# A change to a kernel

A Trainium2 kernel in raw Bass. Each change is traced through the code before it is run; then its result is given, and at the end why.

## The inputs

The reference program's inputs, by name, type and shape:

~~~text
x: float32 [4, 256, 256]
fside_BxSxS_0: float32 [4, 256, 256]
cond_512: float32 [4, 64]
L0_cond_w: float32 [256]
L0_cond_u: float32 [256]
L0_attn_W: float32 [256, 256]
L0_attn_g1: float32 [16]
L0_attn_g2: float32 [16]
L0_attn_g3: float32 [16]
L0_cond2_w: float32 [256]
L0_cond2_u: float32 [256]
L0_ffn_weight: bfloat16 [256, 256]
L0_ffn_bias: bfloat16 [256]
L1_cond_w: float32 [256]
L1_cond_u: float32 [256]
L1_attn_w_q: float32 [256, 256]
L1_attn_w_k: float32 [256, 256]
L1_attn_w_v: float32 [256, 256]
L1_attn_w_o: float32 [256, 256]
L1_cond2_w: float32 [256]
L1_cond2_u: float32 [256]
L1_ffn_w1: float32 [1024, 256]
L1_ffn_w2: float32 [256, 1024]
~~~

## The kernel

This version passes the check below. Parts that the changes do not touch are left out, as marked.

~~~python
from contextlib import ExitStack
import numpy as np
import concourse.bass as bass
from concourse import mybir
ALU = mybir.AluOpType
ACT = mybir.ActivationFunctionType
AX = mybir.AxisListType.X
F32 = mybir.dt.float32
BF16 = mybir.dt.bfloat16
F16 = mybir.dt.float16
UP = 1024.0
FP8 = mybir.dt.float8e4
P = 128
B, T, C = 4, 256, 256
HALF = C // P
TT = T // P
SEG = HALF * T
N = B * SEG
H, D = 16, 16
SLOT = 32
CH = 4
PAIRS = H // 2
LAYERS = 4
HID = 4 * C
EXP30 = float(np.exp(np.float32(30.0)))
ROUND = 12582912.0
EPS_RMS = float(np.finfo(np.float32).eps)
EPS_Q8 = 1e-6
EPS_BIT = 1e-5
BLOCKED = -1e30
QSCALE = float(D) ** -0.5
LOADS = ["ld_k0", "ld_k1", "ld_k2", "ld_k3", "ld_x0", "ld_x1", "ld_x2", "ld_x3", "ld_vec", "ld_cond",
         "ld_ident", "ld_attn0p", "ld_gains", "ld_gcol", "ld_attn0", "ld_ffn0", "ld_attn1", "ld_rope", "ld_w1", "ld_w2"]
STEPS = [
# ... lines 35 to 46 left out
    "wabs_done", "wsum_done", "wscale_done", "wround_done", "wq_done", "tok_done", "x3_done", "xqb_done",
    "xqtr_done", "xqT_done", "po1_free", "g3tr_done", "g3_done", "hid_done", "relu_done", "rowscale_done", "sqr_done", "hq_done", "hqtr_done",
    "hqT_done", "ffn1_done", "res_done", "stored0", "stored1",
]
def build(nc, xT_d, kT_d, vec_d, cond_d, gains_d, gcol_d, attn0_d, attn0p_d, ffn0_d, bias0_d, attn1_d, w1_d, w2_d,
          ident_d, rope_d, out_d):
    ctx = ExitStack()
    with ctx:
        def sb(name, shape, dt=F32):
            return ctx.enter_context(nc.sbuf_tensor(name, shape, dt))
        S = {n: ctx.enter_context(nc.semaphore(n)) for n in LOADS + STEPS}
# ... lines 58 to 62 left out
        G = [sb(f"G{l}", [P, N]) for l in range(LAYERS)]
        RING = 3
        DT = [sb(f"DT{i}", [P, SEG + 8]) for i in range(2)]
# ... lines 66 to 98 left out
        WIDE = 3 * D
        kv = kpf[:, 0:2 * TT * H * WIDE].rearrange("p (n r s) -> p n r s", n=2, s=WIDE)
        TP = [sb(f"TP{i}", [P, CH, T]) for i in range(4)]
        E = sb("E", [P, 6, 2, 2 * T])
# ... lines 103 to 115 left out
        wsc = cond[:, 2, 16:24]
        fs = cond[:, 0:2, :].rearrange("p n (a b c) -> p (n a) b c", a=2, b=16)
        def f16(i, half):
            return TP[i][:].rearrange("p c t -> p (c t)").bitcast(F16)[:, half * CH * T:(half + 1) * CH * T] \
                .rearrange("p (c t) -> p c t", c=CH)
# ... lines 121 to 144 left out
        hrelu = [fwd[:, 1 + i].rearrange("p n c -> p (n c)") for i in range(2)]
        hsq = [ek[:, SEG:3 * SEG], mid[:, 1].rearrange("p n c -> p (n c)")]
        hqb = [kT[:, i * HID // 2:(i + 1) * HID // 2].bitcast(BF16) for i in range(2)]
        hqT = [kT[:, HID + i * HID // 2:HID + (i + 1) * HID // 2].bitcast(BF16) for i in range(2)]
        PS = ctx.enter_context(nc.psum_tensor("PS", [P, 4, 512], F32))
        PM = ctx.enter_context(nc.psum_tensor("PM", [P, 2, 512], F32))
        PO = ctx.enter_context(nc.psum_tensor("PO", [P, 2, 512], F32))
        def seg(b, lo=0, n=SEG):
            return slice(b * SEG + lo, b * SEG + lo + n)
        def wkv_at(n):
            return n // B, n % B, n % RING
        RAMP = 2
        BEFORE = 3 * B - 1
        FILL = (2, 2, 1, 2, 1, 2, 2, 1)
        PART_AT = {}
        for at in range(B * PAIRS):
            for _ in range(FILL[at % PAIRS]):
                n, part = divmod(len(PART_AT), 5)
                if n + RAMP < BEFORE:
                    PART_AT[n + RAMP, part] = at
        LATE = {BEFORE + 1: (0, 0, 2, 6, 8), BEFORE + 2: (3, 4, 6, 9, 11),
                BEFORE + 3: (7, 8, 10, 13, 14), BEFORE + 4: (11, 12, 14, 17, 18)}
        PREP = {1: 1, 2: PAIRS, 3: 2 * PAIRS}
        def parts(p):
            return [key for key, at in PART_AT.items() if at == p]
        def steps0(p, part, lag):
            return [n for n in range(RAMP, BEFORE) if PART_AT[n, part] + lag == p]
        def steps1(p, i, lag=0):
            return [n for n, at in LATE.items() if at[i] + lag == p]
        def prep(p, lag):
            return [b for b, at in PREP.items() if at + lag == p]
        def added(n):
            return 16 * len([m for m in range(1, n + 1) if m % 2 == n % 2])
        SLOTS0 = B * PAIRS + 7
        TILES = B * TT
        LEAD = 4
        HID_AT = (17, 19, 25, 27, 33, 34, 39, 40)
        SQUARE_AT = (17, 19, 25, 27, 34, 34, 39, 40)
        TURN_AT = (21, 23, 29, 31, 36, 37, 41, 42)
        DOWN_AT = (22, 24, 30, 32, 38, 40, 42, 43)
        PROJ_AT = (13, 21, 29, 35)
        ROWS_AT = (15, 23, 31, 37)
        X_AT = (16, 24, 32, 38)
        G3_AT = (12, 20, 28, 30)
        TURNY_AT = (11, 19, 27, 34)
        QK_AT = (-PAIRS, -PAIRS, 0, 1, 7, 8, 15, 16)
        ROT_AT = (-PAIRS, -PAIRS, 0, 1, 8, 9, 16, 17)
        SLOTS1 = range(-PAIRS, DOWN_AT[-1] + 1)
        def max_bank(n):
            return 0 if n == 1 else 2
        def hid_bank(t):
            return 0 if t >= TILES - 4 and t % 2 else 2
        def tiles(table, p):
            return [t for t, at in enumerate(table) if at == p]
        def again_at(p):
            q, odd = divmod(p + 2, 2)
            return [] if odd or not 0 <= q < B * CH else [divmod(q, CH)]
        def turny_at(p):
            return tiles(TURNY_AT, p)
        def downs(p):
            return len([t for t in range(4) if DOWN_AT[t] < p])
        PO1, DOWN_USES = {}, {}
        for p in SLOTS1:
            for b in turny_at(p):
                PO1["rows", b] = len(PO1)
            for key in again_at(p):
                PO1[("again",) + key] = len(PO1)
            for t in tiles(TURN_AT, p):
                PO1["hidden", t] = len(PO1)
            for b in tiles(X_AT, p):
                PO1["x", b] = len(PO1)
            for t in tiles(DOWN_AT, p):
                DOWN_USES[t] = len(PO1)
        block = ctx.enter_context(nc.Block())
# ... lines 219 to 248 left out
        def _(pool):
            count = [0]
            def link(ins):
                count[0] += 1
                ins.then_inc(S["pool_chain"], 1)
                pool.wait_ge(S["pool_chain"], count[0])
            def add_mid(n):
                r, o = n % RING, n % 2
                pool.wait_ge(S["mv_done"], n + 1)
                pool.wait_ge(S["scan_done"], 4 * n + 2)
                nc.gpsimd.dma_start(fwd[:, r], mid[:, o], accum_op=ALU.add).then_inc(S[f"mid_added{o}"], 16)
            def add_back(n):
                r, o = n % RING, n % 2
                pool.wait_ge(S[f"mid_added{o}"], added(n))
                pool.wait_ge(S["scan_done"], 4 * n + 4)
                nc.gpsimd.dma_start(fwd[:, r], bwd[:, o], accum_op=ALU.add).then_inc(S[f"back_added{o}"], 16)
            nc.gpsimd.memset(lnmin[:], 2.0 ** -60).then_inc(S["ln_bias"], 1)
            nc.gpsimd.memset(epsc[:], EPS_RMS).then_inc(S["pads_set"], 1)
# ... lines 267 to 269 left out
            pool.wait_ge(S["cond_tanh"], 1)
            nc.gpsimd.tensor_scalar(fb[:], cth[:], 0.05, 0.45, ALU.mult, ALU.add).then_inc(S["decay_ready"], 1)
            link(nc.gpsimd.tensor_scalar(dtf[:], cth[:], 0.25, 0.75, ALU.mult, ALU.add))
            pool.wait_ge(S["decay_exp"], 2)
            for l in range(LAYERS):
# ... lines 275 to 298 left out
            for p in SLOTS1:
                for b in range(1, B):
# ... lines 301 to 305 left out
                    for u in range(TT):
                        pool.wait_ge(S["rope_done"], TT * b + u + 1)
                        for n, rows in enumerate((kq, kk)):
                            dst = kp[:, b % 2, rows, :][:, u * H:(u + 1) * H, 0:D]
                            nc.gpsimd.tensor_tensor(dst, rot1[u][:, n * H:(n + 1) * H, :],
                                                    rot2[u][:, n * H:(n + 1) * H, :],
                                                    ALU.add).then_inc(S["qkp_done"], 1)
                for n in steps1(p, 1):
                    add_mid(n)
# ... lines 315 to 317 left out
        def _(act):
            nc.scalar.preload_act_table_set("exp_and_others")
            def tanh(s, b):
                if s == 0:
                    act.wait_ge(S[f"ld_x{b}"], 16)
                else:
                    act.wait_ge(S["x_done"], B * (s - 1) + b + 1)
                if s == 1:
                    act.wait_ge(S["proj0_done"], b + 1)
                if s == 2:
                    act.wait_ge(S["xq8_done"], b + 1)
                if s == 3:
                    act.wait_ge(S["vproj_done"], b + 1)
                nc.scalar.activation(sg[:, seg(b)], xT[:, seg(b)], ACT.Tanh, scale=0.5).then_inc(S["tanh_done"], 1)
            def prepare(n):
                l, b, r = wkv_at(n)
# ... lines 334 to 337 left out
                for h in range(HALF):
                    nc.scalar.activation(mid[:, n % 2, 0, h * T:(h + 1) * T], kT[:, seg(b, h * T, T)], ACT.Exp,
                                         bias=vec[:, 1, l, h:h + 1]).then_inc(S["prep_done"], 1)
                if n == 0:
                    act.wait_ge(S["decay_ready"], 1 + LAYERS)
                if n >= 2:
                    act.wait_ge(S["scan_done"], 4 * (n - 1))
                nc.scalar.activation(DT[n % 2][:, 0:SEG].rearrange("p (h t) -> p h t", t=T)[:, :, 1:T],
                                     dec[:, l, b, :, None].broadcast_to([P, HALF, T - 1]),
                                     ACT.Copy).then_inc(S["prep_done"], 1)
            def wkv(n):
                l, b, r = wkv_at(n)
                if n == 0:
                    act.wait_ge(S["den_early"], 1)
                else:
                    act.wait_ge(S[f"back_added{n % 2}"], added(n))
                nc.scalar.activation(fwd[:, r, 0], fwd[:, r, 0], ACT.Ln, bias=lnmin[:]).then_inc(S["ln_done"], 1)
                act.wait_ge(S["ln_done"], n + 1)
                nc.scalar.activation(fwd[:, r, 0], fwd[:, r, 0], ACT.Exp, scale=-1.0).then_inc(S["rec_done"], 1)
            for b in range(B):
                act.wait_ge(S[f"ld_k{b}"], 16)
                nc.scalar.activation(ek[:, seg(b)], kT[:, seg(b)], ACT.Exp).then_inc(S["ek_raw"], 1)
                if b == 0:
                    act.wait_ge(S["ld_vec"], 16)
                    nc.scalar.activation(ew[:], vec[:, 0], ACT.Exp).then_inc(S["decay_exp"], 1)
                    act.wait_ge(S["decay_exp"], 1)
                    nc.scalar.activation(dw[:], ew[:], ACT.Exp, scale=-1.0).then_inc(S["decay_exp"], 1)
                    act.wait_ge(S["cond_sum"], 1)
                    nc.scalar.activation(cth[:], csum[:], ACT.Tanh, scale=0.5).then_inc(S["cond_tanh"], 1)
                    act.wait_ge(S["decay_edge"], 3)
                    prepare(0)
# ... lines 369 to 375 left out
            def square0(b):
                act.wait_ge(S["proj0_done"], b + 1)
                if b >= 1:
                    act.wait_ge(S["ss0_done"], b)
                nc.scalar.activation(sq, PM[:, 0, :], ACT.Square).then_inc(S["sq0_done"], 1)
            def rms(b):
                act.wait_ge(S["ss0_done"], b + 1)
                if b >= 1:
                    act.wait_ge(S["k0_done"], b)
                act.wait_ge(S["pads_set"], 1)
                nc.scalar.activation(rs[:], ss[:], ACT.Ln, scale=1.0 / D, bias=epsc[:]).then_inc(S["rs0_done"], 1)
                act.wait_ge(S["rs0_done"], 2 * b + 1)
                nc.scalar.activation(rs[:], rs[:], ACT.Exp, scale=-0.5).then_inc(S["rs0_done"], 1)
            def weight_abs(n):
                act.wait_ge(S[f"ld_w{n + 1}"], 16)
                nc.scalar.activation(wjunk, (w1f, w2f)[n], ACT.Abs,
                                     accum_out=wsc[:, n:n + 1]).then_inc(S["wabs_done"], 1)
            def weight_round(n):
                act.wait_ge(S["wscale_done"], 1)
                w = (w1f, w2f)[n]
                nc.scalar.activation(w, w, ACT.Copy, scale=wsc[:, 4 + n:5 + n],
                                     bias=ROUND).then_inc(S["wround_done"], 1)
            def kT_copy(b, k):
                act.wait_ge(S["ktr0_done"], HALF * b + k + 1)
                if b >= 2:
                    act.wait_ge(S["qk0_done"], PAIRS * (b - 2) + 4 * k + 4)
                rows = PM[:, k, :].rearrange("p (c t) -> p c t", t=T)
                nc.scalar.activation(khigh[b % 2][:, 2 * k:2 * k + 2], rows, ACT.Copy).then_inc(S["kT0_done"], 1)
                nc.scalar.activation(qhigh[b % 2][:, 2 * k:2 * k + 2], rows, ACT.Copy,
                                     scale=gq[:]).then_inc(S["kT0_done"], 1)
            def yT_copy(b, turned, used, done, scale=1.0):
                act.wait_ge(S[turned], b + 1)
                if b >= 1:
                    act.wait_ge(S[used], b)
                nc.scalar.activation(yT[:], PM[:, 1, :].rearrange("p (h t) -> p h t", h=HALF),
                                     ACT.Copy, scale=scale).then_inc(S[done], 1)
            def rows_copy(q, bank, ready, used, done):
                act.wait_ge(S[ready], q + 1)
                if q >= 2:
                    act.wait_ge(S[used], q - 1)
                nc.scalar.activation(yc[:, q % 2], PO[:, bank, 0:T], ACT.Copy).then_inc(S[done], 1)
            def turned_copy(o):
                act.wait_ge(S["pv2_done"], 2 * o + 2)
                if o >= 2:
                    act.wait_ge(S["out0_done"], o // 2)
                nc.scalar.activation(yB[:, o % 2], PO[:, 1, (o % 2) * T:(o % 2 + 1) * T],
                                     ACT.Copy, scale=gv[:]).then_inc(S["bc_done"], 1)
            square0(0)
            prepare(2)
            rms(0)
            weight_abs(0)
            act.wait_ge(S["gains_done"], 1)
            for k in range(HALF):
                kT_copy(0, k)
            for p in range(SLOTS0):
                b, j = divmod(p, PAIRS)
                if p < B * PAIRS:
                    act.wait_ge(S["qk0_done"], p + 1)
                    if p >= 6:
                        act.wait_ge(S["pv2_done"], (p - 6) // 2 + 1)
                    nc.scalar.activation(E[:, p % 6], PS[:, 2 * (p % 2):2 * (p % 2) + 2, :], ACT.Exp,
                                         bias=negc[:], scale=escale[:]).then_inc(S["e0_done"], 1)
                if p == 0:
                    weight_abs(1)
                if p == 1:
                    wkv(1)
                if j == 2 and 1 <= b <= B:
                    yT_copy(b - 1, "ytr0_done", "out0_done", "yT0_done", gv[:])
                if p % 2 == 0 and 0 <= p // 2 - 1 < B * CH:
                    rows_copy(p // 2 - 1, 0, "pv0_done", "turned0_done", "rows0_done")
                for bb in prep(p, 1):
                    square0(bb)
                for bb in prep(p, 3):
                    rms(bb)
                for bb in prep(p, 5):
                    kT_copy(bb, 0)
                for bb in prep(p, 7):
                    kT_copy(bb, 1)
                if p % 4 == 3 and p >= 7 and (p - 7) // 4 < B * HALF:
                    turned_copy((p - 7) // 4)
                for n in steps0(p, 4, 3):
                    wkv(n)
                for n in steps0(p, 0, -2):
                    prepare(n)
                if p in (3, 5):
                    weight_round((p - 3) // 2)
                if p == 28:
                    prepare(BEFORE)
                if p == 32:
                    for bb in range(B - 1):
                        tanh(1, bb)
            tanh(1, B - 1)
            for b in range(B):
                act.wait_ge(S["ffn0_done"], b + 1)
                nc.scalar.activation(y8[:, b], PS[:, b, :], ACT.Copy, scale=sc8[:, 5:6]).then_inc(S["y8_done"], 1)
                if b >= 1:
                    tanh(2, b - 1)
            tanh(2, B - 1)
            def hqT_copy(t):
                act.wait_ge(S["hqtr_done"], t + 1)
                if t >= 2:
                    act.wait_ge(S["ffn1_done"], t - 1)
                nc.scalar.activation(hqT[t % 2], PO[:, 1, :].bitcast(BF16), ACT.Copy,
                                     bias=-128.0).then_inc(S["po1_free"], 1)
            def square(t):
                act.wait_ge(S["relu_done"], t + 1)
                if t >= 2:
                    act.wait_ge(S["hq_done"], t - 1)
                nc.scalar.activation(hsq[t % 2], hrelu[t % 2], ACT.Square).then_inc(S["sqr_done"], 1)
            def tanh_rows(b):
                act.wait_ge(S["out1_done"], b + 1)
                nc.scalar.activation(sg[:, seg(b)], PM[:, 1, :], ACT.Tanh, scale=0.5).then_inc(S["tanh_done"], 1)
                nc.scalar.activation(x3tok[b], PM[:, 1, :].rearrange("p (u c) -> p u c", u=TT),
                                     ACT.Copy).then_inc(S["x3_done"], 1)
            def g3_copy(b):
                act.wait_ge(S["g3tr_done"], b + 1)
                nc.scalar.activation(G[3][:, seg(b)], PM[:, 0, :], ACT.Copy).then_inc(S["g3_done"], 1)
            def yT1_copy(b):
                act.wait_ge(S["ytr1_done"], b + 1)
                if b >= 1:
                    act.wait_ge(S["out1_done"], b)
                nc.scalar.activation(yT[:], PO[:, 1, :].rearrange("p (h t) -> p h t", h=HALF),
                                     ACT.Copy).then_inc(S["po1_free"], 1)
            def again_copy(b, c):
                act.wait_ge(S["qre_done"], CH * b + c + 1)
                if b >= 2:
                    act.wait_ge(S["s1_done"], 2 * PAIRS * (b - 1))
                nc.scalar.activation(qT1[b % 2][:, c, :], PO[:, 1, 0:T], ACT.Copy).then_inc(S["po1_free"], 1)
            def v1_copy(b):
                act.wait_ge(S["vproj_done"], b + 1)
                act.wait_ge(S["wq_done"], 2)
                if b >= 3:
                    act.wait_ge(S["pv1_done"], CH * (b - 2))
                nc.scalar.activation(vt[:, b % 3, :, 0:D], (PS[:, 3, :], PM[:, 0, :])[b > 0].rearrange("p (h d) -> p h d", d=D),
                                     ACT.Copy).then_inc(S["v1_done"], 1)
            def qTb_copy(b):
                act.wait_ge(S["qtr_done"], b + 1)
                if b >= 2:
                    act.wait_ge(S["mx_mm_done"], PAIRS * (b - 1))
                nc.scalar.activation(qTb[b % 2], PM[:].rearrange("p k (c t) -> p (k c) t", t=T),
                                     ACT.Copy).then_inc(S["qTb_done"], 1)
            def kT1_copy(b):
                act.wait_ge(S["ktr_done"], b + 1)
                if b >= 3:
                    act.wait_ge(S["s1_done"], 2 * PAIRS * (b - 2))
                if b >= 2:
                    act.wait_ge(S["mx_mm_done"], PAIRS * (b - 1))
                rows = (PS[:, 0:2], PM[:])[b > 0]
                if b >= 1:
                    nc.scalar.activation(kTb[b % 2], rows.rearrange("p k (c t) -> p (k c) t", t=T),
                                         ACT.Copy).then_inc(S["kTb_done"], 1)
                else:
                    act.wait_ge(S["kTb_done"], 1)
                nc.scalar.activation(kT1[b % 3][:], rows.rearrange("p k (c t) -> p (k c) t", t=T),
                                     ACT.Copy).then_inc(S["kT1_done"], 1)
            for p in SLOTS1:
                b, j = p // PAIRS, p % PAIRS
                if 0 <= p < B * PAIRS:
                    if p >= 4:
                        act.wait_ge(S["pv1_done"], (p - 4) // 2 + 1)
                    for i in range(2):
                        act.wait_ge(S["s1_done"], 2 * p + i + 1)
                        nc.scalar.activation(E[:, p % 4, i, 0:384], PS[:, i, 0:384], ACT.Exp,
                                             scale=QSCALE).then_inc(S["e1_done"], 1)
                for bb in turny_at(p):
                    yT1_copy(bb)
                for bb, c in again_at(p):
                    again_copy(bb, c)
                if p % 2 == 0 and 0 <= (p - 2) // 2 < B * CH:
                    rows_copy((p - 2) // 2, 0, "pv1_done", "turned1_done", "rows1_done")
                for t in tiles(TURN_AT, p):
                    hqT_copy(t)
                if j == 1 and b + 1 < B:
                    v1_copy(b + 1)
                if j == 2 and b + 1 < B:
                    qTb_copy(b + 1)
                if j == 3 and b + 1 < B:
                    kT1_copy(b + 1)
                for bb in tiles(G3_AT, p):
                    g3_copy(bb)
                for bb in tiles(PROJ_AT, p):
                    tanh_rows(bb)
                for t in tiles(SQUARE_AT, p):
                    square(t)
                for n in steps1(p, 0, -1):
                    prepare(n)
                for n in steps1(p, 3):
                    nc.scalar.preload_act_table_set("natural_log_exp_and_others")
                    if n == BEFORE + 1:
                        wkv(BEFORE)
                    wkv(n)
        @block.vector
        def _(dve):
            count = [0]
            def link(ins):
                count[0] += 1
                ins.then_inc(S["dve_chain"], 1)
                dve.wait_ge(S["dve_chain"], count[0])
            def gate(n):
                l, b, r = wkv_at(n)
                dve.wait_ge(S["rec_done"], n + 1)
                if n == 0:
                    dve.wait_ge(S["num_early"], 1)
                nc.vector.scalar_tensor_tensor(G[l][:, seg(b)], fwd[:, r, 0], 1e8, fwd[:, r, 1], ALU.min,
                                               ALU.mult).then_inc(S["gate_ready"], 1)
            def inputs(n):
                l, b, r = wkv_at(n)
                if l == 0:
                    dve.wait_ge(S["ek_raw"], b + 1)
                    dve.wait_ge(S["decay_ready"], 1)
                    link(nc.vector.tensor_scalar(ek[:, seg(b)], ek[:, seg(b)], EXP30, None, ALU.min))
                    nc.vector.scalar_tensor_tensor(ekv[:, seg(b)], kT[:, seg(b)], fb[:, b:b + 1], ek[:, seg(b)],
                                                   ALU.mult, ALU.mult).then_inc(S["ekv_done"], 1)
                dve.wait_ge(S["prep_done"], 3 * n + 2)
                nc.vector.tensor_scalar(mid[:, n % 2, 0], mid[:, n % 2, 0], EXP30, None,
                                        ALU.min).then_inc(S["m_done"], 1)
                dve.wait_ge(S["m_done"], n + 1)
                nc.vector.scalar_tensor_tensor(mid[:, n % 2, 1], kT[:, seg(b)], fb[:, b:b + 1], mid[:, n % 2, 0],
                                               ALU.mult, ALU.mult).then_inc(S["mv_done"], 1)
            def ahead(n, i):
                l, b, r = wkv_at(n)
                dve.wait_ge(S["prep_done"], 3 * n + 3)
                dve.wait_ge(S["ekv_done"], b + 1)
                if n >= RING:
                    dve.wait_ge(S["gate_ready"], n + 1 - RING)
                src = (ek, ekv)[i]
                nc.vector.tensor_tensor_scan(fwd[:, r, i], DT[n % 2][:, 0:SEG], src[:, seg(b)], 0.0, ALU.mult,
                                             ALU.add).then_inc(S["scan_done"], 1)
            def behind(n, i):
                l, b, r = wkv_at(n)
                if n >= 3:
                    dve.wait_ge(S[f"back_added{n % 2}"], added(n - 2))
                src = (ek, ekv)[i]
                nc.vector.tensor_tensor_scan(bwd[:, n % 2, i, 0:SEG - 1][:, ::-1], src[:, seg(b, 1, SEG - 1)][:, ::-1],
                                             DT[n % 2][:, 1:SEG][:, ::-1], 0.0, ALU.add,
                                             ALU.mult).then_inc(S["scan_done"], 1)
            def summed(n, i, done):
                dve.wait_ge(S["decay_edge"], 3)
                dve.wait_ge(S["scan_done"], 4 * n + 2 + 2 * i)
                link(nc.vector.tensor_tensor(fwd[:, n, i], fwd[:, n, i], bwd[:, n, i], ALU.add))
                dve.wait_ge(S["mv_done"], n + 1)
                nc.vector.tensor_tensor(fwd[:, n, i], fwd[:, n, i], mid[:, n, i], ALU.add).then_inc(S[done], 1)
            def gated(s, b):
                dve.wait_ge(S["tanh_done"], B * s + b + 1)
                dve.wait_ge(S["gate_ready"], B * s + b + 1)
                nc.vector.scalar_tensor_tensor(sg[:, seg(b)], sg[:, seg(b)], 1.0, G[s][:, seg(b)], ALU.add,
                                               ALU.mult).then_inc(S["a_done"], 1)
            def sums0(b):
                dve.wait_ge(S["sq0_done"], b + 1)
                nc.vector.tensor_reduce(ss[:], sq.rearrange("p (h d) -> p h d", d=D), AX,
                                        ALU.add).then_inc(S["ss0_done"], 1)
            def normed(b):
                dve.wait_ge(S["rs0_done"], 2 * b + 2)
                if b >= 2:
                    dve.wait_ge(S["ktr0_done"], HALF * (b - 1))
                    dve.wait_ge(S["pv0_done"], CH * (b - 1))
                for n in range(2):
                    ins = nc.vector.scalar_tensor_tensor(kv[:, b % 2, :, n * D:(n + 1) * D],
                                                         PM[:, 0, :].rearrange("p (h d) -> p h d", d=D), UP,
                                                         rs[:, :, None].broadcast_to([P, TT * H, D]),
                                                         ALU.mult, ALU.mult)
                ins.then_inc(S["k0_done"], 1)
            def low_parts(b, k):
                dve.wait_ge(S["kT0_done"], 2 * (HALF * b + k) + 2)
                rows, cs = PM[:, k, :].rearrange("p (c t) -> p c t", t=T), slice(2 * k, 2 * k + 2)
                nc.vector.scalar_tensor_tensor(khl[b % 2][:, cs], khigh[b % 2][:, cs], gcol[:, 2:3], rows, ALU.mult,
                                               ALU.add).then_inc(S["qT0_done"], 1)
                nc.vector.scalar_tensor_tensor(qlow[b % 2][:, cs], rows, gq[:], qhigh[b % 2][:, cs], ALU.mult,
                                               ALU.subtract).then_inc(S["qT0_done"], 1)
            def residual(done, n, s, b):
                dve.wait_ge(S[done], n)
                nc.vector.tensor_tensor(xT[:, seg(b)], PM[:, 1, :], xT[:, seg(b)], ALU.add).then_inc(S["x_done"], 1)
            dve.wait_ge(S["ld_cond"], 16)
            nc.vector.tensor_reduce(csum[:], cond[:], AX, ALU.add).then_inc(S["cond_sum"], 1)
            inputs(0)
            ahead(0, 0)
# ... lines 652 to 678 left out
            def links(q):
                b, c = divmod(q, CH)
                rows = PO[:, 0, T:2 * T].rearrange("p (u g e) -> p u g e", u=TT, g=4)
                rec = rrec[:, q % 4].rearrange("p g u -> p u g")
# ... lines 683 to 697 left out
            def weight_scale():
                dve.wait_ge(S["wsum_done"], 1)
                link(nc.vector.tensor_scalar(wsc[:, 2:4], PO[:, 1, 0:2], 1.0 / (HID * C), EPS_BIT, ALU.mult,
                                             ALU.max))
                link(nc.vector.reciprocal(wsc[:, 4:6], wsc[:, 2:4]))
                link(nc.vector.tensor_reduce(sc8[:, 2:3], PO[:, 1, P:2 * P], AX, ALU.max))
                link(nc.vector.tensor_scalar(sc8[:, 2:3], sc8[:, 2:3], EPS_Q8, None, ALU.max))
                link(nc.vector.reciprocal(sc8[:, 6:7], sc8[:, 2:3]))
                nc.vector.tensor_scalar(w8q[:], w8[:], sc8[:, 6:7], None, ALU.mult,
                                        saturate=False).then_inc(S["wscale_done"], 1)
            def weight_ternary(n):
                w, q = ((w1f, w1q), (w2f, w2q))[n]
                dve.wait_ge(S["wround_done"], n + 1)
                link(nc.vector.tensor_scalar(q, w, -ROUND, 1.0, ALU.add, ALU.min))
                nc.vector.tensor_scalar(q, q, -1.0, None, ALU.max).then_inc(S["wq_done"], 1)
            def largest(b):
                dve.wait_ge(S["a_done"], B + b + 1)
                link(nc.vector.tensor_reduce(pm[:, b:b + 1], sg[:, seg(b)], AX, ALU.max, apply_absolute_value=True))
            for p in range(SLOTS0):
                b, j = divmod(p, PAIRS)
                for bb in prep(p, 4):
                    normed(bb)
# ... lines 720 to 784 left out
            for b in range(B):
                dve.wait_ge(S["y8_done"], b + 1)
                for h in range(HALF):
                    link(nc.vector.tensor_scalar(y8[:, b, h * T:(h + 1) * T], y8[:, b, h * T:(h + 1) * T],
                                                 bias8[:, h:h + 1], None, ALU.add))
                nc.vector.tensor_tensor(xT[:, seg(b)], xT[:, seg(b)], y8[:, b], ALU.add).then_inc(S["x_done"], 1)
                if b == 1:
                    gated(2, 0)
            def rotary(b, u):
                ps = PM[:, u, :].rearrange("p (h d) -> p h d", d=D)
                swapped = PM[:, u, :].rearrange("p (h a e) -> p h a e", a=2, e=D // 2)[:, :, ::-1, :]
                dve.wait_ge(S["qkproj_done"], TT * b + u + 1)
                if b >= 1:
                    dve.wait_ge(S["qkp_done"], 2 * (TT * (b - 1) + u + 1))
                rows = 2 * H
                first = nc.vector.tensor_tensor(rot1[u], ps, rope[:, u, 0, None, :].broadcast_to([P, rows, D]), ALU.mult)
                sines = rope[:, u, 1, :].rearrange("p (a e) -> p a e", a=2)
                nc.vector.tensor_tensor(rot2[u].rearrange("p h (a e) -> p h a e", a=2), swapped,
                                        sines[:, None].broadcast_to([P, rows, 2, D // 2]),
                                        ALU.mult).then_inc(S["rope_done"], 1)
                link(first)
                if b == 0:
                    dve.wait_ge(S["rope_done"], u + 1)
                    dst = kp[:, 0].rearrange("p (n u h) s -> p n u h s", n=2, u=TT)[:, :, u, :, 0:D]
                    nc.vector.tensor_tensor(dst, rot1[u].rearrange("p (n h) d -> p n h d", n=2),
                                            rot2[u].rearrange("p (n h) d -> p n h d", n=2),
                                            ALU.add).then_inc(S["qkp_done"], 2)
            def negmax(n):
                b, j = divmod(n, PAIRS)
                dve.wait_ge(S["mx_mm_done"], n + 1)
                if j == 0:
                    dve.wait_ge(S["qtr_done"], b + 1)
                for u, (lo, hi) in enumerate(((0, P), (P, 3 * P))):
                    at0 = max_bank(n)
                    nc.vector.tensor_reduce(kp[:, b % 2, u * H + 2 * j:u * H + 2 * j + 2, D], PS[:, at0:at0 + 2, lo:hi], AX,
                                            ALU.max, negate=True).then_inc(S["negmax_done"], 1)
            def heads_out(q):
                b, c = divmod(q, CH)
                rows = PO[:, 0, T:2 * T].rearrange("p (u g e) -> p u g e", u=TT, g=4)
                dve.wait_ge(S["turned1_done"], q + 1)
                link(nc.vector.reciprocal(rrec[:, q % 4].rearrange("p g u -> p u g"), rows[:, :, :, D]))
                if b >= 1 and c == 0:
                    dve.wait_ge(S["ytr1_done"], b)
                nc.vector.tensor_tensor(ytok[:, :, c * 64:(c + 1) * 64].rearrange("p u (g d) -> p u g d", g=4),
                                        rows[:, :, :, 0:D],
                                        rrec[:, q % 4].rearrange("p g u -> p u g")[:, :, :, None]
                                        .broadcast_to([P, TT, 4, D]), ALU.mult).then_inc(S["y1_done"], 1)
            def gated_rows(b):
                dve.wait_ge(S["tanh_done"], 3 * B + b + 1)
                dve.wait_ge(S["g3_done"], b + 1)
                nc.vector.scalar_tensor_tensor(sg[:, seg(b)], sg[:, seg(b)], 1.0, G[3][:, seg(b)], ALU.add,
                                               ALU.mult).then_inc(S["a_done"], 1)
            def quantise(b):
                f = fs[:, b]
                if b >= 2:
                    dve.wait_ge(S["xqtr_done"], b - 1)
                dve.wait_ge(S["a_done"], 3 * B + b + 1)
                a = sg[:, seg(b)].rearrange("p (u c) -> p u c", u=TT)
                link(nc.vector.tensor_reduce(f[:, 0], a, AX, ALU.max, apply_absolute_value=True))
                link(nc.vector.tensor_scalar(f[:, 1], f[:, 0], EPS_BIT, None, ALU.max))
                link(nc.vector.reciprocal(f[:, 2], f[:, 1]))
                link(nc.vector.tensor_scalar(f[:, 3], f[:, 2], 127.0, None, ALU.mult))
                for u in range(TT):
                    link(nc.vector.tensor_scalar(xrnd[b % 2][:, u], a[:, u], f[:, 3, u:u + 1], ROUND, ALU.mult,
                                                 ALU.add))
                nc.vector.tensor_scalar(xqb[b % 2], xrnd[b % 2], -ROUND, 127.0, ALU.add,
                                        ALU.min).then_inc(S["xqb_done"], 1)
                link(nc.vector.tensor_scalar(f[:, 4], f[:, 1], wsc[:, 2:3], 1.0 / 127.0, ALU.mult, ALU.mult))
                link(nc.vector.tensor_tensor(f[:, 5], f[:, 4], f[:, 4], ALU.mult))
            def xqT_copy(b):
                dve.wait_ge(S["xqtr_done"], b + 1)
                nc.vector.tensor_copy(xqT[b].rearrange("p u k t -> p (u k t)"),
                                      PO[:, 1, 0:SEG // 2].bitcast(BF16)).then_inc(S["po1_free"], 1)
            def relu(t):
                b, u = divmod(t, TT)
                f = fs[:, b]
                dve.wait_ge(S["hid_done"], t + 1)
                if t >= 2:
                    dve.wait_ge(S["sqr_done"], t - 1)
                nc.vector.tensor_scalar(hrelu[t % 2], PS[:, hid_bank(t):hid_bank(t) + 2, :], 0.0, None, ALU.max,
                                        ALU.max, accum_out=f[:, 6, u:u + 1]).then_inc(S["relu_done"], 1)
            def row_scales(t):
                b, u = divmod(t, TT)
                f = fs[:, b, :, u:u + 1]
                dve.wait_ge(S["relu_done"], t + 1)
                link(nc.vector.tensor_tensor(f[:, 7], f[:, 6], f[:, 6], ALU.mult))
                link(nc.vector.tensor_scalar(f[:, 8], f[:, 7], f[:, 5], EPS_BIT, ALU.mult, ALU.max))
                link(nc.vector.reciprocal(f[:, 9], f[:, 8]))
                link(nc.vector.tensor_scalar(f[:, 10], f[:, 9], f[:, 5], 127.0, ALU.mult, ALU.mult))
            def hidden_q(t):
                b, u = divmod(t, TT)
                dve.wait_ge(S["sqr_done"], t + 1)
                if t >= 2:
                    dve.wait_ge(S["hqtr_done"], t - 1)
                nc.vector.tensor_scalar(hqb[t % 2], hsq[t % 2], fs[:, b, 10, u:u + 1], 128.0, ALU.mult,
                                        ALU.add).then_inc(S["hq_done"], 1)
                f = fs[:, b, :, u:u + 1]
                link(nc.vector.tensor_scalar(f[:, 11], f[:, 8], wsc[:, 3:4], 1.0 / 127.0, ALU.mult, ALU.mult))
            def final(t):
                b, u = divmod(t, TT)
                dve.wait_ge(S["ffn1_done"], t + 1)
                dve.wait_ge(S["x3_done"], b + 1)
                if t >= 2:
                    dve.wait_ge(S[f"stored{t % 2}"], 16 * (t // 2))
                nc.vector.scalar_tensor_tensor(otile[:, t % 2], PO[:, 1 if t < 4 else 0, 0:C], fs[:, b, 11, u:u + 1], x3tok[b][:, u],
                                               ALU.mult, ALU.add).then_inc(S["res_done"], 1)
            for p in SLOTS1:
                b, j = p // PAIRS, p % PAIRS
                if 0 <= p + LEAD < B * PAIRS:
                    negmax(p + LEAD)
                if p % 2 == 1 and 0 <= (p - 3) // 2 < B * CH:
                    heads_out((p - 3) // 2)
                if p == -PAIRS:
                    dve.wait_ge(S["ld_rope"], 16)
                for t in tiles(ROT_AT, p):
                    rotary(t // TT, t % TT)
                for bb in tiles(PROJ_AT, p - 1):
                    gated_rows(bb)
                for t in tiles(HID_AT, p - 1):
                    hidden_q(t)
                for t in tiles(HID_AT, p):
                    relu(t)
                    row_scales(t)
                for bb in tiles(X_AT, p):
                    xqT_copy(bb)
                for bb in tiles(ROWS_AT, p):
                    quantise(bb)
                for t in tiles(DOWN_AT, p):
                    final(t)
                if p == -PAIRS + 3:
                    dve.wait_ge(S["ktr_done"], 1)
                    nc.vector.tensor_copy(kTb[0], PS[:, 0:2].rearrange("p k (c t) -> p (k c) t",
                                                                       t=T)).then_inc(S["kTb_done"], 1)
                if p in (-2, 5, 13):
                    gated(2, {-2: 1, 5: 2, 13: 3}[p])
                for n in steps1(p, 4):
                    if n == BEFORE + 1:
                        gate(BEFORE)
                    gate(n)
                for n in steps1(p, 0):
                    inputs(n)
                for n in steps1(p, 1):
                    ahead(n, 0)
                for n in steps1(p, 1, 1):
                    ahead(n, 1)
                for n in steps1(p, 2):
                    behind(n, 0)
                for n in steps1(p, 2, 1):
                    behind(n, 1)
        @block.tensor
        def _(pe):
            def project0(b):
                pe.wait_ge(S["a_done"], b + 1)
                if b == 0:
                    pe.wait_ge(S["ld_attn0"], 16)
                else:
                    pe.wait_ge(S["qT0_done"], 4 * b - 2)
                for u in range(TT):
                    for k in range(HALF):
                        ins = nc.tensor.matmul(PM[:, 0, u * C:(u + 1) * C], sg[:, seg(b, k * T + u * P, P)],
                                               w0[:, 0, k, :], start=(k == 0), stop=(k == HALF - 1))
                ins.then_inc(S["proj0_done"], 1)
            def turn0(b, k):
                if k == 0:
                    pe.wait_ge(S["k0_done"], b + 1)
                elif b >= 2:
                    pe.wait_ge(S["x_done"], b - 1)
                for c in (2 * k, 2 * k + 1):
                    for u in range(TT):
                        at = (c % 2) * T + u * P
                        for g in range(4):
                            ins = nc.tensor.matmul(PM[SLOT * g:SLOT * (g + 1), k, at:at + P],
                                                   kv[:, b % 2, u * H + 4 * c + g, 0:SLOT], ident[:],
                                                   start=True, stop=True)
                ins.then_inc(S["ktr0_done"], 1)
            def turn(b, first, done, wait):
                for s, n in wait:
                    pe.wait_ge(S[s], n)
                for c in range(CH):
                    for u in range(TT):
                        src = kp[:, b % 2, first + u * H + 4 * c:first + u * H + 4 * c + 4, :]
                        at = (c % 2) * T + u * P
                        ins = nc.tensor.transpose(PM[:, c // 2, at:at + P], src.rearrange("p g s -> p (g s)"), ident[:])
                ins.then_inc(S[done], 1)
            def scores0(p):
                b, j = divmod(p, PAIRS)
                c = j // 2
                if j % 4 == 0:
                    pe.wait_ge(S["qT0_done"], 4 * b + 2 + j // 2)
                if p >= 2:
                    pe.wait_ge(S["e0_done"], p - 1)
                for u in range(TT):
                    for i in range(2):
                        r = SLOT * (2 * (j % 2) + i)
                        for n, q in enumerate((qhigh, qlow)):
# ... lines 980 to 983 left out
            def values0(q):
                b, c = divmod(q, CH)
                pe.wait_ge(S["e0_done"], 2 * q + 2)
                if q == 0:
# ... lines 988 to 1010 left out
            def turn_rows(q, bank, ready, done):
                pe.wait_ge(S[ready], q + 1)
                for u in range(TT):
                    ins = nc.tensor.transpose(PO[:, bank, T + u * P:T + (u + 1) * P], yc[:, q % 2, u * P:(u + 1) * P],
                                              ident[:])
                ins.then_inc(S[done], 1)
            def turn_y(b, done, wait):
                for s, n in wait:
                    pe.wait_ge(S[s], n)
                for h in range(HALF):
                    for u in range(TT):
                        ins = nc.tensor.transpose(PM[:, 1, h * T + u * P:h * T + (u + 1) * P],
                                                  ytok[:, u, h * P:(h + 1) * P], ident[:])
                ins.then_inc(S[done], 1)
            def project_out(w, ready, n, done):
                pe.wait_ge(S[ready], n)
                for o in range(HALF):
                    for k in range(HALF):
                        ins = nc.tensor.matmul(PM[:, 1, o * T:(o + 1) * T], w[:, k, o * P:(o + 1) * P], yT[:, k, :],
                                               start=(k == 0), stop=(k == HALF - 1))
                ins.then_inc(S[done], 1)
# ... lines 1032 to 1050 left out
            for p in range(SLOTS0):
                b, j = divmod(p, PAIRS)
                if p < B * PAIRS:
                    scores0(p)
# ... lines 1055 to 1103 left out
            def project_v(b):
                if b == 0:
                    pe.wait_ge(S["y8_done"], B)
                else:
                    pe.wait_ge(S["rope_done"], TT * b + 1)
                at = (PS[:, 3], PM[:, 0])[b > 0]
                for u in range(TT):
                    for k in range(HALF):
                        ins = nc.tensor.matmul(at[:, u * C:(u + 1) * C], sg[:, seg(b, k * T + u * P, P)],
                                               w1a[:, k, 2, :], start=(k == 0), stop=(k == HALF - 1))
                ins.then_inc(S["vproj_done"], 1)
# ... lines 1115 to 1131 left out
            ROWS = SLOT
            def maxima(n):
                b, j = divmod(n, PAIRS)
                c = j // 2
                if j == 0:
# ... lines 1137 to 1145 left out
                else:
                    pe.wait_ge(S["negmax_done"], 2 * n)
                rounded = [t for t, at in enumerate(HID_AT) if at < n - LEAD]
                if rounded:
                    pe.wait_ge(S["relu_done"], len(rounded))
# ... lines 1151 to 1159 left out
            def scores1(p):
                b, j = divmod(p, PAIRS)
                c = j // 2
                if j % 2 == 0:
# ... lines 1164 to 1178 left out
            def values1(q):
                b, c = divmod(q, CH)
                pe.wait_ge(S["e1_done"], 4 * q + 4)
                if c == 0:
# ... lines 1183 to 1192 left out
            def free1(key, down):
                pe.wait_ge(S["po1_free"], PO1[key])
                if down:
                    pe.wait_ge(S["res_done"], down)
            def turn_again(b, c):
                pe.wait_ge(S["negmax_done"], 2 * (PAIRS * b + 2 * c + 2))
                free1(("again", b, c), downs(PAIRS * b + 2 * c - 2))
                for u in range(TT):
                    src = kp[:, b % 2, u * H + 4 * c:u * H + 4 * c + 4, :]
                    ins = nc.tensor.transpose(PO[:, 1, u * P:(u + 1) * P], src.rearrange("p g s -> p (g s)"), ident[:])
                ins.then_inc(S["qre_done"], 1)
            def turn_y1(b):
                pe.wait_ge(S["y1_done"], CH * (b + 1))
                free1(("rows", b), downs(TURNY_AT[b]))
                for h in range(HALF):
                    for u in range(TT):
                        ins = nc.tensor.transpose(PO[:, 1, h * T + u * P:h * T + (u + 1) * P],
                                                  ytok[:, u, h * P:(h + 1) * P], ident[:])
                ins.then_inc(S["ytr1_done"], 1)
            def turn_gates(b):
                pe.wait_ge(S["gate_ready"], 3 * B + b + 1)
                pe.wait_ge(S["kT1_done"], min(b + 3, B))
                if b >= 1:
                    pe.wait_ge(S["g3_done"], b)
                for u in range(TT):
                    for k in range(HALF):
                        at = u * C + k * P
                        ins = nc.tensor.transpose(PM[:, 0, at:at + P], G[3][:, seg(b, k * T + u * P, P)], ident[:])
                ins.then_inc(S["g3tr_done"], 1)
# ... lines 1222 to 1236 left out
            def turn_x(b):
                pe.wait_ge(S["xqb_done"], b + 1)
                free1(("x", b), downs(X_AT[b]))
                for u in range(TT):
                    for k in range(HALF):
                        at = (u * HALF + k) * P
                        ins = nc.tensor.transpose(PO[:, 1, 0:SEG // 2].bitcast(BF16)[:, at:at + P],
                                                  xqb[b % 2][:, u, k * P:(k + 1) * P], identb[:])
                ins.then_inc(S["xqtr_done"], 1)
            def hidden(t):
                b, u = divmod(t, TT)
                pe.wait_ge(S["po1_free"], PO1["x", b] + 1)
                pe.wait_ge(S["wq_done"], 2)
                pe.wait_ge(S["negmax_done"], 2 * min(HID_AT[t] + LEAD + 1, B * PAIRS))
                if hid_bank(t) == 0:
                    pe.wait_ge(S["e1_done"], 2 * B * PAIRS)
# ... lines 1253 to 1260 left out
            def turn_hidden(t):
                pe.wait_ge(S["hq_done"], t + 1)
                free1(("hidden", t), downs(TURN_AT[t]))
                for k in range(HID // P):
                    ins = nc.tensor.transpose(PO[:, 1, :].bitcast(BF16)[:, k * P:(k + 1) * P],
                                              hqb[t % 2][:, k * P:(k + 1) * P], identb[:])
                ins.then_inc(S["hqtr_done"], 1)
            def down(t):
                bank = 1 if t < 4 else 0
# ... lines 1270 to 1280 left out
            for p in SLOTS1:
# ... lines 1282 to 1292 left out
                if p % 2 == 1 and 0 <= (p - 3) // 2 < B * CH:
                    turn_rows((p - 3) // 2, 0, "rows1_done", "turned1_done")
                for t in tiles(QK_AT, p):
                    project_qk(t // TT, t % TT)
                if j == 1 and b + 1 < B:
# ... lines 1298 to 1303 left out
                if j == 3 and 0 < b + 1 < B:
                    turn(b + 1, TT * H, "ktr_done", [("qTb_done", b + 2)])
                for bb in tiles(G3_AT, p):
                    turn_gates(bb)
                for bb in tiles(PROJ_AT, p):
                    project_rows(bb)
                for t in tiles(TURN_AT, p):
                    turn_hidden(t)
                for bb in tiles(X_AT, p):
                    turn_x(bb)
                for t in tiles(HID_AT, p):
                    hidden(t)
                for t in tiles(DOWN_AT, p):
                    down(t)
def _channel_major(a):
    return np.ascontiguousarray(a.transpose(2, 0, 1).reshape(HALF, P, B, T).transpose(1, 2, 0, 3)).reshape(P, N)
def _by_rows(a, k):
    return a.reshape(k, P, -1).transpose(1, 0, 2)
def _rope_tables():
    t = np.arange(T, dtype=np.float32)
    inv = (np.float32(1.0) / np.float32(10000.0) ** (np.arange(0, D, 2, dtype=np.float32) / np.float32(D)))
    f = np.outer(t, inv.astype(np.float32)).astype(np.float32)
    cos, sin = np.cos(f), np.sin(f)
    both = np.stack([np.concatenate([cos, cos], 1), np.concatenate([-sin, sin], 1)], 1)
    return np.ascontiguousarray(both.reshape(TT, P, 2, D).transpose(1, 0, 2, 3).astype(np.float32))
def kernel(x, fside_BxSxS_0, cond_512, L0_cond_w, L0_cond_u, L0_attn_W, L0_attn_g1, L0_attn_g2, L0_attn_g3,
# ... lines 1330 to 1333 left out
    A = np.asarray
# ... lines 1335 to 1360 left out
    args = [nc.dram_tensor("in_" + n, a.shape, mybir.dt.from_np(a.dtype), kind="ExternalInput").ap() for n, a in data.items()]
    out = nc.dram_tensor("out", (B * T, C), F32, kind="ExternalOutput").ap()
# ... lines 1363 to 1366 left out
~~~

## The check

Each version is built for the chip and then run in the instruction-level simulator with its race detector on. The run must end, and the outputs must be finite and agree with the reference within bounds. A version can fail by a data race, a semaphore race, a deadlock, NaN or inf, wrong values, a read of memory that it has not written, or a refusal by the build. The simulator fills memory that was never written with NaN and refuses most reads of bytes that still belong to an earlier tile.

## Change 1, to the kernel above

~~~diff
--- before.py
+++ after.py
@@ -482,6 +482,14 @@
                 if t >= 2:
                     act.wait_ge(S["hq_done"], t - 1)
                 nc.scalar.activation(hsq[t % 2], hrelu[t % 2], ACT.Square).then_inc(S["sqr_done"], 1)
+            def hidden_q(t):
+                b, u = divmod(t, TT)
+                act.wait_ge(S["sqr_done"], t + 1)
+                act.wait_ge(S["rowscale_done"], t + 1)
+                if t >= 2:
+                    act.wait_ge(S["hqtr_done"], t - 1)
+                nc.scalar.activation(hqb[t % 2], hsq[t % 2], ACT.Copy, scale=fs[:, b, 10, u:u + 1],
+                                     bias=128.0).then_inc(S["hq_done"], 1)
             def tanh_rows(b):
                 act.wait_ge(S["out1_done"], b + 1)
                 nc.scalar.activation(sg[:, seg(b)], PM[:, 1, :], ACT.Tanh, scale=0.5).then_inc(S["tanh_done"], 1)
@@ -543,6 +551,8 @@
                     again_copy(bb, c)
                 if p % 2 == 0 and 0 <= (p - 2) // 2 < B * CH:
                     rows_copy((p - 2) // 2, 0, "pv1_done", "turned1_done", "rows1_done")
+                for t in tiles(SQUARE_AT, p - 1):
+                    hidden_q(t)
                 for t in tiles(TURN_AT, p):
                     hqT_copy(t)
                 if j == 1 and b + 1 < B:
@@ -870,15 +880,8 @@
                 link(nc.vector.tensor_tensor(f[:, 7], f[:, 6], f[:, 6], ALU.mult))
                 link(nc.vector.tensor_scalar(f[:, 8], f[:, 7], f[:, 5], EPS_BIT, ALU.mult, ALU.max))
                 link(nc.vector.reciprocal(f[:, 9], f[:, 8]))
-                link(nc.vector.tensor_scalar(f[:, 10], f[:, 9], f[:, 5], 127.0, ALU.mult, ALU.mult))
-            def hidden_q(t):
-                b, u = divmod(t, TT)
-                dve.wait_ge(S["sqr_done"], t + 1)
-                if t >= 2:
-                    dve.wait_ge(S["hqtr_done"], t - 1)
-                nc.vector.tensor_scalar(hqb[t % 2], hsq[t % 2], fs[:, b, 10, u:u + 1], 128.0, ALU.mult,
-                                        ALU.add).then_inc(S["hq_done"], 1)
-                f = fs[:, b, :, u:u + 1]
+                nc.vector.tensor_scalar(f[:, 10], f[:, 9], f[:, 5], 127.0, ALU.mult,
+                                        ALU.mult).then_inc(S["rowscale_done"], 1)
                 link(nc.vector.tensor_scalar(f[:, 11], f[:, 8], wsc[:, 3:4], 1.0 / 127.0, ALU.mult, ALU.mult))
             def final(t):
                 b, u = divmod(t, TT)
@@ -900,8 +903,6 @@
                     rotary(t // TT, t % TT)
                 for bb in tiles(PROJ_AT, p - 1):
                     gated_rows(bb)
-                for t in tiles(HID_AT, p - 1):
-                    hidden_q(t)
                 for t in tiles(HID_AT, p):
                     relu(t)
                     row_scales(t)
~~~

### Trace

1. The diff, hunk by hunk.
 - Hunk 1 adds an ACT function `hidden_q(t)`. It reads `hsq[t % 2]` and `fs[:, b, 10, u:u + 1]`, writes `hqb[t % 2]`, waits on `sqr_done`, `rowscale_done` and `hqtr_done`, and increments `hq_done`.
 - Hunk 2 calls it in ACT slot p for `tiles(SQUARE_AT, p - 1)`, after `rows_copy` and before `hqT_copy`.
 - Hunk 3 removes the DVE `hidden_q`. The write of fs row 10 loses its `link` and increments `rowscale_done`. The write of row 11 moves into `row_scales`.
 - Hunk 4 removes the DVE call for `tiles(HID_AT, p - 1)`.

2. Names. `rowscale_done` stands in the printed part of `STEPS`, so `S[...]` has it. `fs`, `hsq` and `hqb` belong to the enclosing function. No printed line used `rowscale_done` before, so DVE is its one writer and the counts run 1 to 8.

3. Operand legality. `hsq[0]` is `ek[:, SEG:3*SEG]`, 1024 fp32 columns. `hqb[0]` is 512 fp32 columns bitcast to BF16, also 1024. `hsq[1]` is `mid[:, 1]` flattened, 2*SEG = 1024. Scale is a [P, 1] fp32 SBUF operand and bias is an immediate. The form `ACT.Copy, scale=wsc[:, 4 + n:5 + n], bias=ROUND` already runs in `weight_round`. A bf16 output of ACT Copy occurs in `hqT_copy`. Neither operand is in PSUM. Copy is filler in every table set, as the Trainium skill's page "ScalarE: Activation LUTs" says, so the earlier `natural_log_exp_and_others` preload does no harm.

4. Values. DVE formed h*s, then +128, and stored bf16. In [128, 256) bf16 has a step of 1, so the store rounds to an integer, and `hqT_copy` subtracts 128. ACT computes the same expression with one fp32 rounding instead of two. Only elements within an fp32 ulp of a tie can move, by one level of 127. The maximum maps to about 255, well below 255.5, so it does not jump to 256. No bounded comparison should notice.

5. Is fs row 10 ready when ACT reads it? `row_scales(t)` writes f[:, 10] with `.then_inc(S["rowscale_done"], 1)`, and ACT has `act.wait_ge(S["rowscale_done"], t + 1)`. DVE issues t = 0..7 in order, so value t+1 means row 10 of tile t is written. Its inputs f[:, 9] and f[:, 5] were both linked.
 The lost link matters only if a later DVE instruction reads or rewrites row 10. The next one reads row 8 (linked) and writes row 11. Each (b, u) has its own column, and `quantise` writes rows 0 to 5, so row 10 has no second writer.

6. Row 11. `final(t)` reads it at DOWN_AT (22, 24, 30, 32, 38, 40, 42, 43). It is now written at HID_AT (17, 19, 25, 27, 33, 34, 39, 40), still on DVE and with `link`. It is written earlier than before, and nothing else owns those bytes. `wsc[:, 3:4]` came from `weight_scale`, long before.

7. Slot table for ACT. SQUARE_AT = (17,19,25,27,34,34,39,40), so `hidden_q` falls at 18, 20, 26, 28, 35, 35, 40, 41. `SLOTS1` ends at 43, so all eight are issued. TURN_AT = (21,23,29,31,36,37,41,42). `hqT_copy(t)`, which needs `turn_hidden(t)` and thus `hq_done` t+1, comes after `hidden_q(t)` in every case.

8. Can `square(t)` now wait for ACT itself for ever? It waits `hq_done` >= t-1.
 - t=2 at slot 25 needs 1, issued at 18. t=3 at 27 needs 2, issued at 20.
 - t=4 and t=5 at 34 need 3 and 4, issued at 26 and 28.
 - t=6 at 39 needs 5 and t=7 at 40 needs 6, both issued at 35.
 Every value is already issued. The same waits protect `hsq[t % 2]` from being overwritten during the read of tile t-2.

9. Can `hidden_q` block ACT in a cycle? Its three waits:
 - `sqr_done` t+1: square(t) is earlier on ACT.
 - `rowscale_done` t+1: square(t) has already waited `relu_done` t+1. After relu(t), DVE has only `row_scales`, whose waits are on its own semaphores.
 - `hqtr_done` t-1: t=2 at 26 needs turn_hidden(0), PE slot 21; t=5 at 35 needs turn_hidden(3), slot 31; t=6 at 40 needs turn_hidden(4), slot 36; t=7 at 41 needs turn_hidden(5), slot 37. PE has already passed those slots to issue hidden(t) at HID_AT, except t=5, where hidden(5) at 34 is also past 31. The `relu_done` that square(t) waited for proves that progress.
 No cycle forms. `hidden` is partly left out, but its slot position is printed.

10. Waits removed from DVE: `sqr_done` t+1 and `hqtr_done` t-1. What else leaned on them? relu(t+2) rewrites `hrelu[t % 2]` and has its own `sqr_done` >= t+1. The next square rewrites `hsq`, covered in step 8. `final`, `quantise` and `xqT_copy` have their own waits. The storage of `xrnd` and `xqb` is in left-out lines, so an alias there cannot be tested.

11. `hqb` lies on kT. `hqb[0]` is kT[0:512] = seg(0), and `hqb[1]` is seg(1). DVE reads seg(0) last in inputs(12), slot 0, and seg(1) in inputs(13), slot 3. The DVE writer used to follow those reads on its own queue; the writer is now ACT. Is the order kept? `rowscale_done` >= 1 comes from DVE slot 17, after both reads. The `TensorE` page of the Trainium skill gives ACT/DVE as strict FIFO, and the chain of `link` waits between has drained DVE past those reads as well. ACT's own readers in `prepare` are earlier on ACT than `square(t)`, whose `sqr_done` the new `hidden_q(t)` waits for; the last, prepare(15), is at slot 10. `hqT` on seg(2) and seg(3) inherits the order through `hq_done` and `hqtr_done`; inputs(15) is at slot 11.

12. PE reads `hqb` after `hq_done` t+1, and ACT rewrites it after `hqtr_done` t-1: tile 2 waits for turn_hidden(0), which is the same buffer. All increments of `hq_done` now come from ACT, in order.

13. Did PE get other ordering from `hq_done` being a DVE increment? down(4) in PO bank 0 must follow heads_out(15), DVE slot 33. PE waits `y1_done` >= 16 in turn_y1(3) at slot 34, before down(4) at 38. The new `hidden_q(4)` also waits for DVE's row_scales(4), which follows heads_out(15) in slot 33. `po1_free` has mixed ACT and DVE writers, but each use of the bank waits for the count before it, and that chain is unchanged. `down` is partly left out; its `DOWN_USES` and `res_done` sources did not move.

14. Weighing. The riskiest new access is ACT's write to `hqb` over kT with DVE as an earlier reader. `act.wait_ge(S["rowscale_done"], t + 1)` closes it, and the same line covers the scale operand. No deadlock, value or legality fault was found. What remains is hidden aliasing in left-out lines. The forecast is a pass.

Verdict before the run: it passes the check (chance of passing: 90 in 100).

### Result

The version passed the check. It also gave the right result on a Trainium2 chip.

## Why change 1 passed

A near version deadlocked:

~~~text
DeadlockException: Deadlock detected!
simulate(): machine quiescent with 5 timeline(s) still parked — deadlock:
  Core 0: ACT waits for an instruction of its own.
  Core 0: ACT is stuck at I-1030 (EventSemaphore, just before kernel.py:491): sqr_done (Sem215) is 4 and must be >= 5. ACT I-1034 (Activation, kernel.py:484) would add 1, but comes 3 instructions after this wait, on the same engine; 3 more instructions would add to it.
  Core 0: PE is stuck at I-4073 (EventSemaphore, just before kernel.py:1266): hq_done (Sem216) is 4 and must be >= 5. ACT I-1031 (Activation, kernel.py:491) would add 1, but comes 1 instruction after I-1030, where ACT is stuck; 3 more instructions would add to it.
[cut]
~~~

From that version to this one:

~~~diff
--- before.py
+++ after.py
@@ -552,5 +552,5 @@
                 if p % 2 == 0 and 0 <= (p - 2) // 2 < B * CH:
                     rows_copy((p - 2) // 2, 0, "pv1_done", "turned1_done", "rows1_done")
-                for t in tiles(HID_AT, p - 1):
+                for t in tiles(SQUARE_AT, p - 1):
                     hidden_q(t)
                 for t in tiles(TURN_AT, p):
~~~

ACT runs its stream in order, so `hidden_q(t)`, which opens with `act.wait_ge(S["sqr_done"], t + 1)`, must come after `square(t)` on that engine. Inside a slot the call to `hidden_q` comes before the call to `square`, so it has to use a later slot. `for t in tiles(SQUARE_AT, p - 1):` puts it exactly one slot after the square of the same tile, for all eight tiles.

The near version used `HID_AT`. The two tables differ at one index: tile 4 has 33 in `HID_AT` and 34 in `SQUARE_AT`. There `hidden_q(4)` ran in slot 34, ahead of `square(4)` in the same slot. The message shows this: ACT is stuck at I-1030 because `sqr_done` is 4 and must be >= 5, and the increment, I-1034, comes later on ACT itself. PE then waits for `hq_done` >= 5, which is `turn_hidden(4)`. With `SQUARE_AT`, tile 4 is quantised in slot 35, before `turn_hidden(4)` in slot 36.

The moved access is ordered too. `act.wait_ge(S["rowscale_done"], t + 1)` covers the scale operand written by DVE. `act.wait_ge(S["hqtr_done"], t - 1)` covers PE's read of the `hqb` buffer being reused. The rule comes from the code and the message.

The trace in hindsight. Steps 7 to 9 decided it: slots 18, 20, 26, 28, 35, 35, 40, 41 each lie one past the matching `SQUARE_AT` entry and before the matching `TURN_AT` entry. Step 9 has one false phrase, "except t=5": hidden(5) is in PE slot 34, past turn_hidden(3) in slot 31, so there is no exception. The same step left out t=3 (needs turn_hidden(1), slot 23, hidden(3) in 27) and t=4 (needs turn_hidden(2), slot 29, hidden(4) in 33); both hold. Steps 10 and 13 left doubts about the storage of `xrnd` and `xqb` and about `down`; the simulator run found no fault there, and the chip run gave the right result. The tie argument in step 4 was an estimate that the passing comparison bears out.

To carry over. When work moves onto the engine that produces its input, compare, tile by tile, the slot and the order within the slot of both calls. Two schedule tables that agree everywhere but one index are enough to make that engine wait for itself.
